# A change to a kernel

A Trainium2 kernel in raw Bass. Each change is traced through the code before it is run; then its result is given, and at the end why.

## The inputs

From the reference program:

~~~python
kernel_name = 'mk_vit_tower_d2_tok_img1024_r4_d17c4e'
~~~

The reference program's inputs, by name, type and shape:

~~~text
x: float32 [16, 3, 96, 96]
L0_tok_W: float32 [256, 768]
L0_tok_b: float32 [256]
L0_tok_cls_token: float32 [1, 1, 256]
L0_tok_pos_embed: float32 [1, 37, 256]
L0_attn_W_kv: float32 [256, 64]
L0_attn_g_kv: float32 [64]
L0_attn_W_kdec: float32 [64, 256]
L0_attn_W_vdec: float32 [64, 256]
L0_attn_W_q: float32 [256, 128]
L0_attn_W_qdec: float32 [128, 256]
L0_attn_W_krope: float32 [256, 512]
L0_attn_W_qrope: float32 [128, 512]
L0_attn_W_o: float32 [256, 256]
L0_ffn_shared_up: float32 [1, 256, 1024]
L0_ffn_shared_down: float32 [1, 1024, 256]
L0_ffn_routed_up: float32 [8, 256, 1024]
L0_ffn_routed_down: float32 [8, 1024, 256]
L0_ffn_router_w: float32 [256, 8]
L1_attn_w_in: float32 [256, 256]
L1_attn_w_x: float32 [256, 96]
L1_attn_w_dt: float32 [64, 256]
L1_attn_b_dt: float32 [256]
L1_attn_A_log: float32 [256, 16]
L1_attn_Dp: float32 [256]
L1_ffn_gate_weight: float32 [64, 256]
L1_ffn_e_bias: float32 [64]
L1_ffn_w1: float32 [64, 128, 256]
L1_ffn_w2: float32 [64, 256, 128]
L1_ffn_w3: float32 [64, 128, 256]
L1_ffn_shared_gate: float32 [256, 256]
L1_ffn_shared_up: float32 [256, 256]
L1_ffn_shared_down: float32 [256, 256]
~~~

## The kernel

This version passes the check below. Parts that the changes do not touch are left out, as marked.

~~~python
from contextlib import ExitStack
import numpy as np
import concourse.bass as bass
from concourse import mybir
F32 = mybir.dt.float32
BF16 = mybir.dt.bfloat16
ALU = mybir.AluOpType
ACT = mybir.ActivationFunctionType
AX = mybir.AxisListType
P = 128
B = 16
T = 37
NT = B * T
# ... lines 14 to 21 left out
NH, HD, RD = 16, 16, 32
R_KV, R_Q = 64, 128
SCALE = float(HD + RD) ** -0.5
IMGS = 3
GR = IMGS * T
GROUPS = [(g * GR, min(GR, NT - g * GR)) for g in range(-(-NT // GR))]
NG = len(GROUPS)
MASKED = -1e30
PROBS = 4
SCR_ROPE = 16 * NT + NG * NH * 32 + 2 * NT + 2 * NT + 4 * P
# ... lines 32 to 73 left out
def vit_tower(nc, A, out):
    ctx = ExitStack()
    with ctx:
        def sb(name, shape, dt=F32):
            return ctx.enter_context(nc.sbuf_tensor(name, shape, dt))
        def sem(name):
            return ctx.enter_context(nc.semaphore(name))
        PS = ctx.enter_context(nc.psum_tensor("PS", [P, 8, 512], F32))
# ... lines 82 to 89 left out
        ident = sb("ident", [P, P])
# ... lines 91 to 93 left out
        maskb = sb("maskb", [GR, 4, GR], BF16)
        before = sb("before", [P, 8, 8])
# ... lines 96 to 139 left out
        (qk, vpad, OT, kvn, qc, wkac, rt) = views(
            (P, (2, 4, 2, NT)), (GR, (NG, NH, 32)), (P, (2, NT)), (R_KV, (NT,)), (P, (NT,)), (R_KV, (4, P)),
            (P, (2, 4, NT)))
        rope_at = SCR_ROPE
        prob = scratch[0:GR, rope_at:rope_at + PROBS * 8 * GR].rearrange("p (b h n) -> p b h n", b=PROBS, h=8)
        probT = scratch[0:GR, rope_at + PROBS * 8 * GR:rope_at + (PROBS + 4) * 8 * GR].rearrange("p (b h n) -> p b h n", b=4, h=8)
        assert rope_at + (PROBS + 4) * 8 * GR <= SCR
# ... lines 147 to 157 left out
        mx = sb("mx", [GR, NH])
        rsum = sb("rsum", [GR, 2, NH])
# ... lines 160 to 205 left out
            (32 + NS, (NT,)), (NS, (NT,)), (NS, (NT,)), (96, (NT,)),
            (P, (BA, NT)), (P, (STATES, 2, NT)), (P, (RING, NT)), (P, (2, NT)), (P, (CROWS, NT)))
        rows_c = nc.dram_tensor("rows_c", (NS, NT), F32, kind="Internal").ap()
        inp3 = sb("inp3", [96, NT], BF16)
        a_neg = sb("a_neg", [P, 2, NS])
        zerosb = sb("zerosb", [P, 512], BF16)
        w1s = sb("w1s", [P, SLOTS1, W1C])
        (silu_g, hT1, posm1, xe1, xeT1, ysp, hTs, sgs, acc_sb) = views(
            (P, (2, FIRST)), (P, (SLOTS1, NT)), (P, (NTILE, NR1 + 1)), (P, (2, 2, XGW)), (P, (2, 2 * MC)), (P, (2, D)),
            (P, (2, MC)), (P, (2, MC)), (P, (2, NTILE, D)))
        wsp = w0dn[:, :, :, :].rearrange("p s f d -> p (s f d)")[:, 0:GROUP * W1C].rearrange("p (q w) -> p q w", q=GROUP)
        oh = sb("oh", [P, 2, NTILE, MC], BF16)
        iota1 = sb("iota1", [P, TS])
        negslot = sb("negslot", [P, 1])
        tokens = sb("tokens", [P, NTILE + 1, 3], BF16)
        found = sb("found", [P, 2])
        idx_nxt = sb("idx_nxt", [P, 2], mybir.dt.uint32)
        idx_cur = sb("idx_cur", [P, 2, 2], mybir.dt.uint32)
        gate_cur = sb("gate_cur", [P, 2])
        xg = nc.dram_tensor("xg", (XROWS, XGW), F32, kind="Internal").ap()
        acc = [nc.dram_tensor(f"acc{q}", (XROWS, D), F32, kind="Internal").ap() for q in range(2)]
        scores = sb("scores", [P, NTILE, NR1])
        sfc = sb("sfc", [P, NTILE, NR1])
# ... lines 229 to 234 stand in the diff
        gates1 = sb("gates1", [P, NTILE, NR1 + 2])
        validb = sb("validb", [P, NTILE], BF16)
        early_b = sb("early_b", [P, NTILE, 3], BF16)
        upto = sb("upto", [NR1, NR1])
        place = sb("place", [NR1, NS1])
        numbers = sb("numbers", [NR1, 3])
        kept = sb("kept", [NR1, 1])
        dense = sb("dense", [NR1, 3])
        active = sb("active", [NR1, 4])
        rank_n = sb("rank_n", [NR1, 4])
        onehot = sb("onehot", [NR1, NLIST])
        sums_f = sb("sums_f", [1, 6])
        loops_f = sb("loops_f", [1, 4])
        counts = sb("counts", [1, 2])
        lists = sb("lists", [1, LM_AT + 1], mybir.dt.int32)
        patch_in = [sem(f"patch_in{k}") for k in range(KP)]
        pos_in = sem("pos_in")
        attn_in = sem("attn_in")
        attn2_in = sem("attn2_in")
        route_in = sem("route_in")
        scan_in = sem("scan_in")
        embed_mm = sem("embed_mm")
        dve_step = sem("dve_step")
        act_step = sem("act_step")
        var_ready = sem("var_ready")
        std_ready = sem("std_ready")
        shift_ready, xn_ready, xn_act = sem("shift_ready"), sem("xn_ready"), sem("xn_act")
        xT_mm = sem("xT_mm")
        xT_lo = sem("xT_lo")
        xT_hi = sem("xT_hi")
        sq_rms_ready, rrms_qc_ready, kvrow_kvn_ready = (
            sem(n) for n in ("sq_rms_ready", "rrms_qc_ready", "kvrow_kvn_ready"))
        kvq_mm = sem("kvq_mm")
        rope_mm, rope_read, rope_done = sem("rope_mm"), sem("rope_read"), sem("rope_done")
# ... lines 269 to 275 stand in the diff
        route0_mm, route0_step, r0_exp = sem("route0_mm"), sem("route0_step"), sem("r0_exp")
        up_in = [sem(f"up_in{s}") for s in range(SLOTS0 + 1)]
        dn_in = [sem(f"dn_in{s}") for s in range(SLOTS0 + 1)]
        dve_zeroed = sem("dve_zeroed")
        tail_ready = sem("tail_ready")
        items_ready, slots_ready, sorted_out = sem("items_ready"), sem("slots_ready"), sem("sorted_out")
        xe_in = [sem(f"xe_in{s}") for s in range(SLOTS0)]
        y_out = [sem(f"y_out{s}") for s in range(SLOTS0)]
        yg_in = [[sem(f"yg_in{k}_{t}") for t in range(NTILE)] for k in range(K0)]
        pool_passed = sem("pool_passed")
        xeT_mm, xeT_ready = sem("xeT_mm"), sem("xeT_ready")
        yT_ready, yback_mm = sem("yT_ready"), sem("yback_mm")
        up_mm, gelu_done, y_mm, y_taken = sem("up_mm"), sem("gelu_done"), sem("y_mm"), sem("y_taken")
        late_mm = sem("late_mm")
        u_mm = sem("u_mm")
        dtw_mm, dtw_ready = sem("dtw_mm"), sem("dtw_ready")
        bc_mm, b_c_ready = sem("bc_mm"), sem("b_c_ready")
        inp_part, inp_rest = sem("inp_part"), sem("inp_rest")
        rows_out, cb_in = sem("rows_out"), [sem(f"cb_in{q}") for q in range(2)]
        sp_taken_max = sem("sp_taken_max")
        dt_mm, sp_abs, sp_ln = sem("dt_mm"), sem("sp_abs"), sem("sp_ln")
        spexp_ready = sem("spexp_ready")
        dt_ready, dtu_ready, a_exp, a_ring_ready = sem("dt_ready"), sem("dtu_ready"), sem("a_exp"), sem("a_ring_ready")
        g_mm, inp_ready, du_ready = sem("g_mm"), sem("inp_ready"), sem("du_ready")
# ... lines 300 to 326 left out
        YT_PARTS = ((0, 3 * P), (3 * P, NT - 3 * P))
# ... lines 328 to 370 left out
        def _(sp):
# ... lines 372 to 376 left out
            sp.dma_start(ident[:, :], A["ident"]).then_inc(pos_in, 16)
# ... lines 378 to 400 left out
            for s, (a, b) in ((0, (0, part)), (1, (part, part + 3 * P)), (1, (part + 3 * P, 2 * part))):
                sp.dma_start(rows_by_expert[a:b].rearrange("(p r) d -> p r d", p=P),
                             zeros[:, :].unsqueeze(1).broadcast_to([P, (b - a) // P, D])).then_inc(y_out[s], 16)
# ... lines 404 to 435 left out
            sp.dma_start(xg[NT:XROWS, :].rearrange("(p r) d -> p (r d)", r=2).rearrange("p (q w) -> p q w", w=2 * XGW // 4),
                         zeros[0:(XROWS - NT) // 2, 0:2 * XGW // 4].unsqueeze(1).broadcast_to(
# ... lines 438 to 441 left out
            sp.dma_start(cb[:, 0:2, :], rows_c[0:2, :].unsqueeze(0).broadcast_to([P, 2, NT])).then_inc(cb_in[0], 16)
            for n in range(2, NS):
# ... lines 444 to 447 left out
                sp.dma_start(cb[:, n % CROWS, :], rows_c[n].unsqueeze(0).broadcast_to([P, NT])).then_inc(cb_in[n % 2], 16)
# ... lines 449 to 471 left out
            sp.dma_start(xg[4 * P:NT, D:XGW], gates1[0:ROWS[4], 4, :]).then_inc(xg_in, 16)
            def load_experts(i, at, items):
                for s in range(SLOTS1):
                    x = i * 2 + (4 + s)
                    e = load_up(bass.ds(at(i, s), 1), x, s)
                    if items:
                        for q in range(2):
                            load_sparse(i, 2 * s + q)
                    load_down(e, x, s)
            with sp.Fori(0, short) as i:
                load_experts(i, lambda i, s: i * 2 + (HE + s), True)
            with sp.Fori(short, wide) as i:
                load_experts(i, lambda i, s: (i - short) * 2 + (FE + 2 + s), True)
            with sp.Fori(wide, both) as i:
                load_experts(i, lambda i, s: (i - wide) * 2 + (ME + s), True)
            load_experts(both, lambda i, s: mids * 2 + (ME + s), False)
            for q in range(2):
                sp.wait_ge(acc_done[q], both * 32 + 16 * ZEROED)
                sp.dma_start(acc_sb[:, q, 0:4, :], acc[q][0:4 * P, :].rearrange("(p t) d -> p t d", t=4)).then_inc(acc_in[q], 16)
                sp.dma_start(acc_sb[0:ROWS[4], q, 4, :], acc[q][4 * P:NT, :]).then_inc(acc_in[q], 16)
            for t in (4, 0, 2):
                store_rows(sp, t, both)
            sp.wait_ge(out_done, 16 * NTILE)
# ... lines 495 to 500 stand in the diff
            return rt_c if k % 3 == 2 else rt[:, k % 3]
        @block.gpsimd
        def _(pool):
            nc.gpsimd.memset(vpad[:, :, :, :], 0.0).then_inc(pool_zeroed, 1)
            nc.gpsimd.memset(zeros[:, :], 0.0).then_inc(pool_zeroed, 1)
            for k in range(7):
                u, odd = divmod(k, 2)
                m, r = 2 * (u // 2) + odd, rope_buffer(k)
# ... lines 509 to 521 stand in the diff
                for j in range(2):
                    nc.gpsimd.indirect_dma_start(
                        xe[:, s, j * D:(j + 1) * D], None, xrow,
                        bass.IndirectOffsetOnAxis(ap=idx0[:, s, j:j + 1], axis=0)).then_inc(xe_in[s], 16)
            for s in range(SLOTS0):
                pool.wait_ge(y_out[s], ROWS_ZEROED[s])
            pool.wait_ge(items_ready, 2)
            iters0 = pool.value_load(items[0:1, ITERS_AT:ITERS_AT + 1], min_val=2, max_val=PAIRS0 + 1)
            pool.wait_ge(tail_ready, 1)
            before_last = [pool.value_load(items[0:1, BEFORE_LAST + s:BEFORE_LAST + s + 1], min_val=0,
                                           max_val=PAIRS0) for s in range(SLOTS0)]
            pool.wait_ge(xe_in[0], 32)
            pool.wait_ge(up_in[0], 16)
            for t in range(NTILE):
                for k in range(K0):
                    nc.gpsimd.indirect_dma_start(
                        rows_by_expert, bass.IndirectOffsetOnAxis(ap=slots[0:ROWS[t], k, t:t + 1], axis=0),
                        xn[0:ROWS[t], t, :], None).then_inc(sorted_out, 16)
            pool.wait_ge(sorted_out, 16 * NTILE * K0)
            with pool.Fori(0, iters0) as i:
                for s in range(SLOTS0):
                    pool.wait_ge(xeT_mm, i * SLOTS0 + (s + 1))
                    pool.dma_start(xe[:, s, :].rearrange("p (j d) -> p j d", j=2),
                                   by_expert[i * SLOTS0 + (SLOTS0 + s)].rearrange("j p d -> p j d")).then_inc(xe_in[s], 16)
# ... lines 546 to 562 left out
            for q in range(2):
                for z in range(ZEROED):
                    pool.dma_start(acc[q][3 * P * z:3 * P * (z + 1), :].rearrange("(p r) d -> p r d", r=3),
                                   zeros[:, :].unsqueeze(1).broadcast_to([P, 3, D])).then_inc(acc_done[q], 16)
# ... lines 567 to 613 left out
        def _(act):
            steps = [0]
            def link(ins):
                steps[0] += 1
                ins.then_inc(act_step, 1)
                act.wait_ge(act_step, steps[0])
            def layernorm(l):
# ... lines 621 to 630 left out
                nc.scalar.copy(xT[:, 1, a * P:b * P], PS[:, XT_BANK[l] + 1, 0:(b - a) * P]).then_inc(xT_hi, 1)
            layernorm(0)
            for t in range(NTILE):
                act.wait_ge(kvq_mm, t + 1)
                nc.scalar.activation(kvsq[:, t, :], PS[:, KV_BANK[t], 0:R_KV], ACT.Square,
                                     accum_out=ssq[:, t:t + 1]).then_inc(sq_rms_ready, 1)
            act.wait_ge(sq_rms_ready, NTILE)
            nc.scalar.activation(rms[:, :], ssq[:, :], ACT.Sqrt, bias=RMS_EPS, scale=1.0 / R_KV).then_inc(sq_rms_ready, 1)
            act.wait_ge(rrms_qc_ready, 1)
            for t in range(NTILE):
                nc.scalar.activation(kvrow[:, t, :], PS[:, KV_BANK[t], 0:R_KV], ACT.Copy,
                                     scale=rrms[:, t:t + 1]).then_inc(kvrow_kvn_ready, 1)
            act.wait_ge(kvq_mm, NTILE + 2)
            nc.scalar.activation(kvn, PS[0:R_KV, 4:6, :].rearrange("p b n -> p (b n)")[:, 0:NT], ACT.Copy,
                                 scale=g_kv[:, 0:1]).then_inc(kvrow_kvn_ready, 1)
            act.wait_ge(pool_zeroed, 1)
            def v_of(i, g0, n, rows):
                src = PS[0:rows, V_BANK[i], (g0 % 2) * D:(g0 % 2 + n) * D].rearrange("p (g q r j d) -> p r (g q) j d", g=n, q=2, r=2, j=4)
                dst = vpad[0:rows, g0:g0 + n].rearrange("p g (q r j) c -> p r (g q) j c", q=2, r=2, j=4)
                for r in range(2):
                    last = nc.scalar.copy(dst[:, r, :, :, HD * r:HD * (r + 1)], src[:, r])
                return last
            def keep_v(i):
                act.wait_ge(v_mm, i + 1)
                if i < NG // 2 - 1:
                    v_of(i, 2 * i, 2, GR).then_inc(v_ready, 1)
                else:
# ... lines 658 to 675 stand in the diff
                p = prob[0:rows, u % PROBS, :, 0:rows]
                act.wait_ge(s_shift, u // 2 + 1)
                nc.scalar.activation(p, p, ACT.Exp).then_inc(exp_ready, 1)
            def keep_transposed(u, qs=(0, 1)):
                g, x = divmod(u, 2)
                rows = GROUPS[g][1]
                if g >= 2:
                    act.wait_ge(pv_mm, g - 1)
                for q in qs:
                    k = 2 * u + q
                    act.wait_ge(pt_mm, k + 1)
                    nc.scalar.copy(probT[0:rows, u % 4, 4 * q:4 * q + 4, 0:rows],
                                   PS[0:rows, 4 + k % 2, 0:4 * GR].rearrange("p (c n) -> p c n", c=4)[:, :, 0:rows]).then_inc(pt_ready[q], 1)
# ... lines 689 to 696 stand in the diff
                    keep_v(1)
                    keep_v(2)
                if g:
                    keep_transposed(2 * g - 1, (0,))
                exps(2 * g + 1)
                if g >= 2:
                    keep_output(g - 2)
                if g == NG - 1:
                    nc.scalar.activation(rms[:, :], ssq[:, :], ACT.Sqrt, bias=RMS_EPS, scale=1.0 / R_KV)
                keep_transposed(2 * g)
            keep_output(NG - 2)
            keep_transposed(2 * NG - 1, (0,))
            keep_output(NG - 1)
            layernorm(1)
            act.wait_ge(route0_step, 1)
            nc.scalar.activation(lg0[:, :, :], lg0[:, :, :], ACT.Exp).then_inc(r0_exp, 1)
            act.wait_ge(dtw_mm, 2)
            act.wait_ge(dve_zeroed, 2)
            nc.scalar.copy(dtlow_w[:, :], PS[0:R_DT, 5, 0:D]).then_inc(dtw_ready, 1)
            for w in range(2):
                last = nc.scalar.copy(bc_w[:, :, 32 * w:32 * w + NS],
                                      PS[:, 5, D:D + 4 * NS].rearrange("p (k w n) -> p k w n", k=2, w=2)[:, :, w, :])
            last.then_inc(dtw_ready, 1)
# ... lines 720 to 738 left out
            nc.scalar.copy(dt_w[:, :, :].rearrange("p k n -> p (k n)"), PS[:, 5, :]).then_inc(dtw_ready, 1)
# ... lines 740 to 755 left out
            for n in range(NS):
                for c in range(2):
# ... lines 758 to 765 left out
                    if k == 0:
                        act.wait_ge(bc_mm, 1)
                        for m in range(2):
                            nc.scalar.copy(bT[32 * m:32 * m + NS, 0:HALF], PS[64 * m:64 * m + NS, 4 + m, 0:HALF]).then_inc(b_c_ready, 1)
                if n == 0:
                    for m in range(2):
                        nc.scalar.copy(cT[:, half(m)], PS[64 * m + 32:64 * m + 32 + NS, 4 + m, 0:HALF]).then_inc(b_c_ready, 1)
                    act.wait_ge(inp_ready, 2)
                    nc.scalar.copy(inp3[0:NS, :], inpT).then_inc(inp_part, 1)
                if n == 1:
                    act.wait_ge(inp_rest, 1)
                    nc.scalar.copy(inp3[32:32 + NS, :], rest[32:32 + NS, :]).then_inc(inp_part, 1)
                if n == 2:
                    act.wait_ge(inp_rest, 2)
                    nc.scalar.copy(inp3[64:64 + NS, :], rest[64:64 + NS, :]).then_inc(inp_part, 1)
            nc.scalar.activation(rms[:, :], ssq[:, :], ACT.Sqrt, bias=RMS_EPS, scale=1.0 / R_KV)
            act.wait_ge(yT_mm, PATCHED + 1)
            for p, (c0, width) in enumerate(YT_PARTS):
                nc.scalar.copy(du[:, 0, c0:c0 + width], PS[:, 4 + p, 0:width]).then_inc(lower_kept, 1)
            act.wait_ge(yT_mm, PATCHED + 2)
            nc.scalar.copy(du[:, 1, 0:YT_PARTS[0][1]], PS[:, 6, 0:YT_PARTS[0][1]]).then_inc(upper_kept[0], 1)
            layernorm(3)
            nc.scalar.activation(rms[:, :], ssq[:, :], ACT.Sigmoid)
            for p, (a, b) in enumerate(ROUTER_PARTS):
                n, rows = ((2, P), (1, ROWS[4]))[p]
                act.wait_ge(xn_ready, 3 * 3 + 2 + p)
                nc.scalar.copy(h[0:rows, 4 * p:4 * p + n, :].rearrange("p t d -> p (t d)"),
# ... lines 793 to 796 left out
            def silu_part(x, part, bank, n, c0, width):
                act.wait_ge(gu_mm, x * 2 + n)
                return nc.scalar.activation(silu_g[:, part, 0:width], PS[:, bank, 0:width], ACT.Silu)
            def silu_of(x, halves=(0, 1), parts=PARTS1):
                for n in halves:
                    c0, width = parts[n]
                    silu_part(x, n, 2 * n, n + 1, c0, width).then_inc(silu_ready, 1)
            def silu_of_first(x, s):
                silu_part(x, s, 2 * s, 2, 0, FIRST).then_inc(silu_ready, 2)
            def keep_items(hh, q):
                act.wait_ge(t_mm, hh * 2 + (q + 1))
                nc.scalar.copy(xeT1[:, q, :], PS[:, 6 + q, 0:2 * MC]).then_inc(xeT1_ready, 1)
# ... lines 809 to 846 left out
        def _(dve):
# ... lines 848 to 853 left out
            def link(ins):
                step(ins)
                settle()
            def layernorm(l, last_tile, first_of_last=None):
# ... lines 858 to 865 left out
                link(nc.vector.reciprocal(rstd[:, a:b], std[:, a:b]))
# ... lines 867 to 876 left out
                def normalize_last():
                    dve.wait_ge(std_ready, 2 * l + 2)
                    link(nc.vector.reciprocal(rstd[:, b:NTILE], std[:, b:NTILE]))
# ... lines 880 to 892 left out
            def rank_of(score):
                sj = score.unsqueeze(2).broadcast_to([P, NTILE, 8, 8])
                se = score.unsqueeze(3).broadcast_to([P, NTILE, 8, 8])
                step(nc.vector.tensor_tensor(cmp_gt[:, :, :, :], sj, se, ALU.is_gt))
                link(nc.vector.tensor_tensor(cmp_eq[:, :, :, :], sj, se, ALU.is_equal))
                link(nc.vector.tensor_tensor(cmp_eq[:, :, :, :].rearrange("p t e j -> p t (e j)"),
                                             cmp_eq[:, :, :, :].rearrange("p t e j -> p t (e j)"),
                                             before[:, :, :].rearrange("p e j -> p (e j)").unsqueeze(1).broadcast_to([P, NTILE, 64]),
                                             ALU.mult))
                link(nc.vector.tensor_tensor(cmp_gt[:, :, :, :], cmp_gt[:, :, :, :], cmp_eq[:, :, :, :], ALU.add))
                link(nc.vector.tensor_reduce(rank[:, :, :], cmp_gt[:, :, :, :], AX.X, ALU.add))
# ... lines 904 to 921 left out
            step(nc.vector.memset(rsum[:, :, :], 0.0))
            dve.wait_ge(sq_rms_ready, NTILE + 1)
            settle()
            nc.vector.reciprocal(rrms[:, :], rms[:, :]).then_inc(rrms_qc_ready, 1)
# ... lines 926 to 929 left out
            def rope_product(k, j, bank, tab):
                return nc.vector.tensor_tensor(
                    rope_buffer(k)[:, j, :].rearrange("p (n b t) -> p n b t", n=2, t=T),
                    PS[:, bank:bank + 2, 0:HALF].rearrange("p n (b t) -> p n b t", t=T),
                    (ropet if k % 4 >= 2 else ropeq)[:, tab, :].unsqueeze(1).unsqueeze(1).broadcast_to([P, 2, 8, T]), ALU.mult)
# ... lines 935 to 938 left out
                    dve.wait_ge(rope_mm, tile + 1)
                    if part == 0:
                        for odd in range(2):
                            k = 2 * unit + odd
                            if k >= 3:
                                dve.wait_ge(rope_done, k - 2)
                            rope_product(k, 1, bank, 2 + odd)
                            last = rope_product(k, 2, bank, 4 + odd)
                    else:
                        odd = part - 1
                        rope_product(2 * unit + odd, 0, bank, odd)
                        last = rope_product(2 * unit + odd, 3, bank, 2 + odd)
                    last.then_inc(rope_read, 1)
            dve.wait_ge(rope_read, 12)
            r = rope_buffer(7)
            nc.vector.tensor_tensor(qk[:, 1, 3, 0, :], r[:, 0, :], r[:, 1, :], ALU.subtract)
            nc.vector.tensor_tensor(qk[:, 1, 3, 1, :], r[:, 2, :], r[:, 3, :], ALU.add).then_inc(rope_add, 1)
            def scores_in(g, a, b):
                rows = GROUPS[g][1]
                return PS[0:rows, a:b, 0:4 * GR].rearrange("p j (m n) -> p j m n", m=4)[:, :, :, 0:rows]
            def shift_scores(g):
                rows = GROUPS[g][1]
                u = 2 * g + 1
# ... lines 962 to 967 stand in the diff
                link(nc.vector.tensor_reduce(m8, scores_in(g, 2, 4), AX.X, ALU.max, negate=True))
                if u >= PROBS:
# ... lines 970 to 985 stand in the diff
                                        ALU.add).then_inc(h_attn, 1)
                dve.wait_ge(h_attn, t + 1)
                step(nc.vector.bn_stats(stats[:, t, :], h[:, t, :]))
            def keep_transposed(u):
                g, x = divmod(u, 2)
                rows = GROUPS[g][1]
                if g >= 2:
                    dve.wait_ge(pv_mm, g - 1)
                dve.wait_ge(pt_mm, 2 * u + 2)
                nc.vector.tensor_copy(probT[0:rows, u % 4, 4:8, 0:rows],
                                      PS[0:rows, 5, 0:4 * GR].rearrange("p (c n) -> p c n", c=4)[:, :, 0:rows]).then_inc(pt_ready[1], 1)
            for g in range(NG):
# ... lines 998 to 1008 stand in the diff
            dve.wait_ge(route0_mm, 1)
            logits = PS[:, 7, 0:NTILE * 8].rearrange("p (t e) -> p t e", t=NTILE)
            def over_e(v, n=8):
                return v[:, :].unsqueeze(2).broadcast_to([P, NTILE, n])
            link(nc.vector.tensor_reduce(r5[:, :], logits, AX.X, ALU.max))
            nc.vector.tensor_tensor(lg0[:, :, :], logits, over_e(r5), ALU.subtract).then_inc(route0_step, 1)
            dve.wait_ge(r0_exp, 1)
            link(nc.vector.tensor_reduce(r5[:, :], lg0[:, :, :], AX.X, ALU.add))
            link(nc.vector.reciprocal(r5[:, :], r5[:, :]))
            link(nc.vector.tensor_tensor(p0[:, :, :], lg0[:, :, :], over_e(r5), ALU.mult))
            dve.wait_ge(route_in, 11 * 16)
            rank_of(p0[:, :, :])
            nc.vector.scalar_tensor_tensor(chosen0b[:, :, :], rank[:, :, :], float(K0), over_e(validb), ALU.is_lt,
                                           ALU.mult).then_inc(route0_step, 1)
            for tiles in EARLY:
                a, b = tiles[0], tiles[-1] + 1
                nc.vector.tensor_tensor(h[:, a:b, :], h[:, a:b, :], xn[:, a:b, :], ALU.add).then_inc(y_taken, 1)
            step(nc.vector.tensor_tensor(h[:, LATE[0]:NTILE, :], h[:, LATE[0]:NTILE, :], xn[:, LATE[0]:NTILE, :], ALU.add))
            step(nc.vector.memset(ones16[:, :], 1.0))
            dve.wait_ge(route0_mm, 2)
            earlier0 = PS[:, 7, 64:64 + NTILE * 8].rearrange("p (t e) -> p t e", t=NTILE)
            tokens_of = PS[:, 7, 112:120]
            step(nc.vector.tensor_scalar(sized[:, 0, :], tokens_of, float(TSS), None, ALU.is_gt))
# ... lines 1032 to 1035 left out
            link(nc.vector.tensor_tensor(nitems2[:, :, :], sized[:, :, :],
                                         nitems[:, :].unsqueeze(1).broadcast_to([P, 2, 8]), ALU.mult))
# ... lines 1038 to 1041 left out
            step(nc.vector.tensor_tensor(place2[:, :, :],
                                         place[0:1, 0:ITEMS0].rearrange("p (i s) -> p s i", s=SLOTS0)[:, 0:1, :].broadcast_to([1, 2, PAIRS0]),
                                         upto_items[0:1, :, 7:8].broadcast_to([1, 2, PAIRS0]), ALU.is_le))
            link(nc.vector.tensor_scalar(first_row[:, :, :], first_slot[:, :, :], float(TS), 1.0, ALU.mult, ALU.add))
            step(nc.vector.tensor_reduce(counts[:, 0:2], place2[:, :, :], AX.X, ALU.add))
            link(nc.vector.tensor_tensor(first_row[:, :, :], first_row[:, :, :], sized[:, :, :], ALU.mult))
            link(nc.vector.tensor_tensor(first_row[:, 0, :], first_row[:, 0, :], first_row[:, 1, :], ALU.add))
            link(nc.vector.tensor_tensor(slot_of[:, :, :], earlier0,
                                         first_row[:, 0:1, :].broadcast_to([P, NTILE, 8]), ALU.add))
# ... lines 1051 to 1060 left out
            link(nc.vector.tensor_reduce(slot_in[:, :, :], in_reach[:, :, :, :], AX.X, ALU.add))
# ... lines 1062 to 1064 left out
            def match_slots(s):
                nc.vector.tensor_tensor(oh0[:, s, :, :], iota1[:, :].unsqueeze(1).broadcast_to([P, NTILE, TS]),
                                        slot_in[:, s, :].unsqueeze(2).broadcast_to([P, NTILE, TS]),
                                        ALU.is_equal).then_inc(route0_step, 1)
            def rows_of_slots(s):
                dve.wait_ge(route0_mm, 3 + s)
                link(nc.vector.tensor_reduce(found0[:, s, :], PS[0:HS, 7, 128 + 4 * s:132 + 4 * s].rearrange("p (j c) -> p j c", j=2),
                                             AX.X, ALU.add))
                nc.vector.tensor_scalar(idx0[:, s, :], found0[:, s, :], float(NT - 1), None, ALU.min).then_inc(slots_ready, 1)
            match_slots(0)
            step(nc.vector.tensor_tensor(item_cmp[:, 0:SLOTS0, :], flat_upto[0:1, :].unsqueeze(1).broadcast_to([1, SLOTS0, 16]),
                                         place[0:1, 0:SLOTS0].unsqueeze(2).broadcast_to([1, SLOTS0, 16]), ALU.is_lt))
            settle()
            link(nc.vector.tensor_reduce(item_e[:, 0:SLOTS0], item_cmp[:, 0:SLOTS0, :], AX.X, ALU.add))
# ... lines 1079 to 1085 left out
            link(nc.vector.tensor_tensor(item_cmp[:, :, :], flat_upto[0:1, :].unsqueeze(1).broadcast_to([1, NIT0, 16]),
                                         place[0:1, 0:NIT0].unsqueeze(2).broadcast_to([1, NIT0, 16]), ALU.is_lt))
            step(nc.vector.tensor_scalar(big_f[:, :], counts[:, 0:1], 1.0, None, ALU.max))
            link(nc.vector.tensor_reduce(item_e[:, :], item_cmp[:, :, :], AX.X, ALU.add))
# ... lines 1090 to 1097 left out
            link(nc.vector.tensor_reduce(counts[:, 0:1], last_first[:, :], AX.X, ALU.max))
            link(nc.vector.tensor_scalar(cmp_items[:, :, :], place[0:1, 0:ITEMS0].rearrange("p (i s) -> p s i", s=SLOTS0),
                                         counts[:, 0:1], None, ALU.is_le))
            link(nc.vector.tensor_reduce(before_last_f[:, :], cmp_items[:, :, :], AX.X, ALU.add))
            nc.vector.tensor_copy(items[:, BEFORE_LAST:BEFORE_LAST + SLOTS0], before_last_f[:, :]).then_inc(tail_ready, 1)
            for k in range(K0):
                link(nc.vector.tensor_tensor(rank[:, :, :], slot_of[:, :, :],
                                             slots8[:, :, k:k + 1].broadcast_to([P, NTILE, 8]), ALU.is_equal))
                link(nc.vector.tensor_tensor(rank[:, :, :], rank[:, :, :], p0[:, :, :], ALU.mult))
                link(nc.vector.tensor_reduce(gate_k[:, k, :], rank[:, :, :], AX.X, ALU.add))
# ... lines 1108 to 1227 left out
            for x in (slice(c0, c0 + width) for c0, width in YT_PARTS):
                nc.vector.tensor_tensor(hc[:, 3 + (NS - 1) % 3, x], hs[:, (NS - 1) % STATES, 1, x], cb[:, (NS - 1) % CROWS, x],
                                        ALU.mult).then_inc(hc_ready, 1)
            c0, width = YT_PARTS[1]
            dve.wait_ge(yT_mm, PATCHED + 3)
            nc.vector.tensor_copy(du[:, 1, c0:c0 + width], PS[:, 7, 0:width]).then_inc(upper_kept[1], 1)
# ... lines 1234 to 1244 left out
            def hidden(x, slot, halves=(0, 1), parts=PARTS1):
                for n in halves:
                    c0, width = parts[n]
                    dve.wait_ge(silu_ready, x * 2 + (n + 1))
                    nc.vector.tensor_tensor(hT1[:, slot, c0:c0 + width], silu_g[:, n, 0:width], PS[:, 2 * n + 1, 0:width],
# ... lines 1250 to 1269 left out
            for p, (a, b) in enumerate(ROUTER_PARTS):
                dve.wait_ge(sig_ready, p + 1)
                link(nc.vector.tensor_tensor(sfc[:, a:b, :], scores[:, a:b, :],
                                             e_bias[:, :].unsqueeze(1).broadcast_to([P, b - a, NR1]), ALU.add))
                for t in range(a, b):
                    for g in range(NGRP):
                        step(nc.vector.max(top8g[:, t * NGRP + g, :], sfc[:, t, 8 * g:8 * g + 8]))
# ... lines 1277 to 1288 left out
            link(nc.vector.tensor_tensor(tmp[:, :, :].rearrange("p t (g e) -> p (t g) e", g=NGRP),
                                         sfc[:, :, :].rearrange("p t (g e) -> p (t g) e", g=NGRP),
                                         gscore[:, :, :].rearrange("p t g -> p (t g)").unsqueeze(2).broadcast_to([P, NTILE * NGRP, 8]),
                                         ALU.mult))
            for t in range(NTILE):
                step(nc.vector.max(top8[:, t, :], tmp[:, t, :]))
            settle()
            for t in range(NTILE):
                step(nc.vector.match_replace(tmp[:, t, :], top8[:, t, :], tmp[:, t, :], REMOVED))
            settle()
            nc.vector.tensor_scalar(chosenb[:, :, :], tmp[:, :, :], REMOVED, None, ALU.is_equal).then_inc(choice_ready, 1)
# ... lines 1300 to 1328 left out
            for k, n in enumerate((NDS // 2, NDM // 2, NDF // 2, NS1 // GROUP)):
                step(nc.vector.tensor_reduce(sums_f[:, k:k + 1], PS[0:1, 7, at:at + n], AX.X, ALU.add))
# ... lines 1331 to 1344 left out
            link(nc.vector.scalar_tensor_tensor(scores[:, :, :], tmp[:, :, :], REMOVED, scores[:, :, :], ALU.is_equal, ALU.mult))
            link(nc.vector.tensor_reduce(r5[:, :], scores[:, :, :], AX.X, ALU.add))
            link(nc.vector.tensor_scalar(r5[:, :], r5[:, :], 1e-20, None, ALU.add))
            link(nc.vector.reciprocal(r5[:, :], r5[:, :]))
# ... lines 1349 to 1356 left out
            step(nc.vector.scalar_tensor_tensor(chosen[:, :, :], tmp[:, :, :], REMOVED, over_e(validb, NR1), ALU.is_equal, ALU.mult))
# ... lines 1358 to 1365 left out
            def match_items(at, hh):
                for q in range(2):
# ... lines 1368 to 1370 left out
                    nc.vector.tensor_tensor(
                        oh[:, q, :, :], iota1[:, 0:MC].unsqueeze(1).broadcast_to([P, NTILE, MC]),
                        posm1[:, :, bass.ds(col, 1)].broadcast_to([P, NTILE, MC]), ALU.is_equal).then_inc(oh_ready, 1)
            def rows_of_items(n, bank=5):
                dve.wait_ge(l_mm, n)
                got = PS[:, bank, 0:6].rearrange("p (q c) -> p q c", q=2)
                nc.vector.tensor_reduce(found[:, :], got[:, :, 0:2], AX.X, ALU.add).then_inc(row_steps, 1)
# ... lines 1378 to 1463 left out
        def _(pe):
# ... lines 1465 to 1468 left out
            def transpose_xn(l, tiles, fill=0):
                for t in tiles:
                    xn_landed(pe, l, t)
                    for c in range(2):
                        bank, at = (XT_BANK[l] + c, t) if t < NTILE - 1 else (XT_BANK[l] + 2, c)
                        last = nc.tensor.transpose(PS[:, bank, at * P:(at + 1) * P],
                                                   xn[:, t, c * P:(c + 1) * P], ident[:, :])
# ... lines 1476 to 1509 left out
            for t in range(NTILE):
                pe.wait_ge(kvrow_kvn_ready, t + 1)
                last = nc.tensor.transpose(PS[0:R_KV, 4 + t // 4, (t % 4) * P:(t % 4 + 1) * P], kvrow[:, t, :], ident[:, :])
# ... lines 1513 to 1534 left out
            def scores_start(g, quads=(0, 1, 2, 3)):
                rows = GROUPS[g][1]
                for j in quads:
                    mm(PS[0:rows, score_bank(g, j), 0:4 * GR].rearrange("p (m n) -> p m n", m=4)[:, :, 0:rows], identb[0:rows, 0:rows],
                       maskb[0:rows, :, 0:rows], start=True, stop=False)
            def scores_of(g, m):
                c0, rows = GROUPS[g]
                for ab in range(2):
                    for j in range(4):
                        r = slice(32 * j, 32 * j + 32)
                        last = mm(PS[0:rows, score_bank(g, j), m * GR:m * GR + rows], qk[r, 0, m, ab, c0:c0 + rows], qk[r, 1, m, ab, c0:c0 + rows],
                                  start=False, stop=m == 3 and ab == 1)
                return last
            def next_scores(g):
# ... lines 1549 to 1551 left out
                pe.wait_ge(exp_ready, 3 * g - 2)
# ... lines 1553 to 1555 left out
                if not other:
                    pe.wait_ge(exp_ready, 3 * g - 1)
                    scores_start(g, (1,))
                for m in range(4):
                    last = scores_of(g, m)
                last.then_inc(s_mm, 1)
            pe.wait_ge(rope_read, 10)
            scores_start(0)
            for m in range(2):
                pe.wait_ge(rope_done, 3 + m)
                scores_of(0, m)
            def make_v(i):
                for g in (2 * i, 2 * i + 1):
                    c0, rows = GROUPS[g]
                    last = mm(PS[0:rows, V_BANK[i], (g % 2) * D:(g % 2 + 1) * D], kvn[:, c0:c0 + rows], wvdec[:, :],
                              start=True, stop=True)
                last.then_inc(v_mm, 1)
            pe.wait_ge(rope_read, 11)
            make_v(0)
            pe.wait_ge(rope_done, 7)
            scores_of(0, 2)
            pe.wait_ge(rope_add, 1)
            scores_of(0, 3).then_inc(s_mm, 1)
            make_v(1)
            pe.wait_ge(rope_read, 12)
# ... lines 1581 to 1587 stand in the diff
                        pe.wait_ge(pt_ready[q], u)
                    for y in range(4):
                        last = nc.tensor.transpose(PS[0:rows, 4 + k % 2, y * GR:y * GR + rows], prob[0:rows, u % PROBS, 4 * q + y, 0:rows],
                                                   ident[0:rows, 0:rows])
                    last.then_inc(pt_mm, 1)
            def times_v(g):
# ... lines 1594 to 1599 stand in the diff
                    for j in range(4):
                        last = mm(PS[32 * j:32 * j + 32, 7, (m // 2) * GR:(m // 2) * GR + rows], vpad[0:rows, g, 4 * m + j, :],
                                  probT[0:rows, (2 * g + j // 2) % 4, 4 * (j % 2) + m, 0:rows], start=m % 2 == 0, stop=m % 2 == 1)
                last.then_inc(pv_mm, 1)
            def project_out(t):
                pe.wait_ge(o_ready, t + 2)
                if t < 3:
                    if t:
                        pe.wait_ge(h_attn, t)
                else:
                    pe.wait_ge(exp_ready, 3 * NG - 1)
                for m in range(2):
                    last = mm(PS[0:ROWS[t], WO_BANK[t], 0:D], OT[:, m, t * P:t * P + ROWS[t]], wo[:, m, :], start=m == 0, stop=m == 1)
                last.then_inc(wo_mm, 1)
            def scan_low_weights():
                for e in range(2):
                    last = mm(PS[0:R_DT, 5, 0:D], w_x[:, e, 0:R_DT], w_inT[:, e, :], start=e == 0, stop=e == 1)
                last.then_inc(dtw_mm, 1)
            def scan_bc_weights():
                for k in range(2):
                    for e in range(2):
                        last = mm(PS[:, 5, D + k * 2 * NS:D + (k + 1) * 2 * NS], w_inT[:, e, k * P:(k + 1) * P], w_x[:, e, R_DT:R_DT + 2 * NS],
                                  start=e == 0, stop=e == 1)
                last.then_inc(dtw_mm, 1)
# ... lines 1624 to 1629 left out
            for g in range(NG):
                if g + 1 < NG:
# ... lines 1632 to 1645 left out
            times_v(NG - 1)
# ... lines 1647 to 1688 left out
            def transpose_item(s, width):
                for j, n in enumerate(PART[width]):
                    for c in range(2):
                        last = nc.tensor.transpose(PS[:, 7, c * TS + j * HS:c * TS + j * HS + n],
                                                   xe[0:n, s, j * D + c * P:j * D + (c + 1) * P], ident[0:n, 0:n])
# ... lines 1694 to 1711 left out
            def rows_back(i, s):
                pe.wait_ge(y_taken, i * SLOTS0 + (2 * NE + s))
                pe.wait_ge(yT_ready, i * (SLOTS0 * 2) + (2 * s + 2))
                for c in range(2):
                    for j, n in enumerate(PART[TS]):
                        last = nc.tensor.transpose(PS[0:n, 6, j * D + c * P:j * D + (c + 1) * P],
                                                   yT[:, c, j * HS:j * HS + n], ident[:, :])
# ... lines 1719 to 1795 left out
            def add_to_yT(src, c, parts=(0, 1), start=False):
                for p in parts:
                    c0, width = YT_PARTS[p]
                    last = mm(PS[:, 4 + 2 * c + p, 0:width], ident[:, :], src[:, c0:c0 + width], start=start, stop=True,
                              skip_group_check=True)
                return last
            def add_h(c):
                for p, tiles in enumerate(((0, 1, 2), (3, 4))):
                    for t in tiles:
                        at = t * P - YT_PARTS[p][0]
                        mm(PS[:, 4 + 2 * c + p, at:at + ROWS[t]], h[0:ROWS[t], t, c * P:(c + 1) * P], ident[0:ROWS[t], 0:ROWS[t]],
                           start=False, stop=True, skip_group_check=True)
            def y_rows(c, tiles):
                for t in tiles:
                    last = nc.tensor.transpose(PS[0:ROWS[t], t // 2, (t % 2) * D + c * P:(t % 2) * D + (c + 1) * P],
                                               du[:, c, t * P:t * P + ROWS[t]], ident[:, :])
# ... lines 1812 to 1874 left out
            def expert_up_part(s, n, j, bank=None, done=1, parts=PARTS1, steps=(0, 1)):
                c0, width = parts[n]
                for c in steps:
                    w = (2 * j + c) * F1
                    last = mm(PS[:, (2 * n if bank is None else bank) + j, 0:width], w1s[:, s, w:w + F1], xT[:, c, c0:c0 + width],
# ... lines 1880 to 1939 left out
            def transpose_rows(hh, s, q):
                pe.wait_ge(xe1_in[q], hh * 16 + 16)
                pe.wait_ge(ysp_ready, hh * 2 + (q + 1))
                for c in range(2):
                    last = nc.tensor.transpose(PS[:, 6 + q, c * MC:(c + 1) * MC], xe1[:, s, q, c * P:(c + 1) * P], ident[:, :])
# ... lines 1945 to 2031 left out
def shape_constants():
    bf = np.dtype("bfloat16")
    f = np.float32
    r = np.arange(GR)
# ... lines 2036 to 2050 left out
    before = np.broadcast_to(np.tril(np.ones((8, 8), f), -1), (P, 8, 8))
# ... lines 2052 to 2061 left out
    return dict(validb=valid.astype(bf), upto=np.triu(np.ones((NR1, NR1), f)),
                early_b=np.stack([valid, early, middle], 2).astype(bf),
                place=np.ascontiguousarray(np.broadcast_to(np.arange(1, NS1 + 1, dtype=f), (NR1, NS1))),
                iota1=np.ascontiguousarray(np.broadcast_to(np.arange(1, TS + 1, dtype=f), (P, TS))),
                negslot=-(NT + np.arange(MC, dtype=f)).reshape(P, 1), tokens=tokens.astype(bf),
                numbers=np.stack([e, e + 1, np.ones(NR1, f)], 1),
                ident=np.eye(P, dtype=f), identb=np.eye(P, dtype=f).astype(bf),
                onesb=np.ones((P, P), bf), upperb=np.triu(np.ones((P, P), f), 1).astype(bf),
                maskb=np.ascontiguousarray(np.broadcast_to(np.where(ok, 0.0, MASKED).astype(f)[:, None, :], (GR, 4, GR))).astype(bf),
# ... lines 2071 to 2074 left out
def head_quads(w, a, b, at):
    o = np.zeros((w.shape[0], 4, 4, 32), w.dtype)
    w4 = w.reshape(w.shape[0], 4, 4, w.shape[1] // NH)
# ... lines 2078 to 2084 left out
def kernel(**inputs):
    import concourse.bacc as bacc
    from concourse.bass_utils import run_bass_kernel_spmd
    I = {k: np.asarray(v) for k, v in inputs.items()}
# ... lines 2089 to 2100 left out
    a["wo"] = I["L0_attn_W_o"].reshape(2, 2, 4, HD, D).transpose(2, 1, 3, 0, 4).reshape(P, 2, D)
    a["wvdec"] = I["L0_attn_W_vdec"]
    a["wkac"] = head_quads(I["L0_attn_W_kdec"], 0, HD, 0)
# ... lines 2104 to 2107 left out
    a["wqa"] = head_quads(I["L0_attn_W_qdec"], 0, HD, 0) + head_quads(qr, 0, 16, 16)
# ... lines 2109 to 2122 left out
    a["e_bias"] = np.broadcast_to(I["L1_ffn_e_bias"], (P, NR1))
# ... lines 2124 to 2141 left out
~~~

## The check

Each version is built for the chip and then run in the instruction-level simulator with its race detector on. The run must end, and the outputs must be finite and agree with the reference within bounds. A version can fail by a data race, a semaphore race, a deadlock, NaN or inf, wrong values, a read of memory that it has not written, or a refusal by the build. The simulator fills memory that was never written with NaN and refuses most reads of bytes that still belong to an earlier tile. The race detector takes semaphore waits and drains, with what follows from them, as order. Queue order serves between TensorE's matmuls and transposes, except in the row-tile case below; on another engine it does not order a compute instruction's write after an earlier compute instruction's read, whatever the distance. It also counts as data races, when nothing orders them, two engines on one PSUM bank and 32-partition quadrant, reads included; two matmuls from different row tiles of one tiling mode into one bank and quadrant; and two Pool instructions in which different Q7 cores both read or both write the same 16 partitions, the cores being counted from each operand's start partition. A wait on an engine's compute instruction covers its earlier compute instructions. Most reads of SBUF or PSUM bytes last written under another tensor's name are refused, padding included.

## Change 1, to the kernel above

~~~diff
--- before.py
+++ after.py
@@ -229,6 +229,7 @@
         top8g = sb("top8g", [P, NTILE * NGRP, 8])
         gscore = sb("gscore", [P, NTILE, NGRP])
         tmp = sb("tmp", [P, NTILE, NR1])
+        rinv = [a[0:GR, 0:4, :].rearrange("p t e -> p (t e)") for a in (sfc, tmp)]
         top8 = sb("top8", [P, NTILE, 8])
         chosen = sb("chosen", [P, NTILE, NR1])
         chosenb = sb("chosenb", [P, NTILE, NR1], BF16)
@@ -269,7 +270,7 @@
         v_mm, v_ready, pool_zeroed = sem("v_mm"), sem("v_ready"), sem("pool_zeroed")
         s_mm, s_shift, max_ready = sem("s_mm"), sem("s_shift"), sem("max_ready")
         exp_ready, rope_add = sem("exp_ready"), sem("rope_add")
-        sums_ready, p_ready = sem("sums_ready"), sem("p_ready")
+        sums_ready, o_copied = sem("sums_ready"), sem("o_copied")
         pt_mm, pt_ready = sem("pt_mm"), [sem(f"pt_ready{q}") for q in range(2)]
         pv_mm, o_ready, wo_mm = sem("pv_mm"), sem("o_ready"), sem("wo_mm")
         h_attn = sem("h_attn")
@@ -495,6 +496,8 @@
         KV_BANK = (0, 6, 7, 5, 1)
         WO_BANK = (6, 6, 6, 0, 1)
         V_BANK = (4, 5, 7)
+        def parts_of_7(q, rows):
+            return PS[:, 7, q * GR:(q + 2) * GR].rearrange("p (m n) -> p m n", m=2)[:, :, 0:rows]
         def score_bank(g, j):
             return 6 if j == 1 and g in (1, 3) else j
         def rope_buffer(k):
@@ -509,13 +512,6 @@
                 pool.wait_ge(rope_read, 3 * u + 2 + odd)
                 nc.gpsimd.tensor_tensor(qk[:, u % 2, m, 0, :], r[:, 0, :], r[:, 1, :], ALU.subtract)
                 nc.gpsimd.tensor_tensor(qk[:, u % 2, m, 1, :], r[:, 2, :], r[:, 3, :], ALU.add).then_inc(rope_done, 1)
-            for u in range(2 * NG):
-                g, x = divmod(u, 2)
-                rows = GROUPS[g][1]
-                pool.wait_ge(sums_ready, u + 1)
-                nc.gpsimd.tensor_tensor(prob[0:rows, u % PROBS, :, 0:rows], prob[0:rows, u % PROBS, :, 0:rows],
-                                        rsum[0:rows, g % 2, 8 * x:8 * x + 8].unsqueeze(2).broadcast_to([rows, 8, rows]),
-                                        ALU.mult).then_inc(p_ready, 1)
             pool.wait_ge(xg_in, ROWS_IN)
             for s in range(SLOTS0):
                 pool.wait_ge(slots_ready, 2 + s)
@@ -658,18 +654,21 @@
                     v_of(i, 2 * i, 1, GR)
                     v_of(i, 2 * i + 1, 1, GROUPS[-1][1]).then_inc(v_ready, 1)
             keep_v(0)
+            def sum_at(i):
+                j, m = divmod(i, 4)
+                return 8 * (m // 2) + 2 * j + m % 2
             def exps_of_heads(g):
                 rows = GROUPS[g][1]
                 if 2 * g >= PROBS:
                     act.wait_ge(pt_mm, 2 * (2 * g - PROBS) + 2)
-                    act.wait_ge(p_ready, 2 * (g - 2) + 1)
+                    act.wait_ge(sums_ready, g - 1)
                 for j in range(2):
                     act.wait_ge(max_ready, 2 * g + j + 1)
                     for i in range(4 * j, 4 * j + 4):
                         last = nc.scalar.activation(prob[0:rows, (2 * g) % PROBS, i, 0:rows],
                                                     PS[0:rows, score_bank(g, j), (i % 4) * GR:(i % 4) * GR + rows], ACT.Exp,
                                                     bias=mx[0:rows, i:i + 1],
-                                                    accum_out=rsum[0:rows, g % 2, i:i + 1])
+                                                    accum_out=rsum[0:rows, g % 2, sum_at(i):sum_at(i) + 1])
                     last.then_inc(exp_ready, 1)
             def exps(u):
                 rows = GROUPS[u // 2][1]
@@ -689,8 +688,7 @@
             def keep_output(g):
                 c0, rows = GROUPS[g]
                 act.wait_ge(pv_mm, g + 1)
-                nc.scalar.copy(OT[:, :, c0:c0 + rows],
-                               PS[:, 7, 0:2 * GR].rearrange("p (m n) -> p m n", m=2)[:, :, 0:rows]).then_inc(o_ready, 1)
+                nc.scalar.copy(OT[:, :, c0:c0 + rows], parts_of_7(0, rows)).then_inc(o_copied, 1)
             for g in range(NG):
                 exps_of_heads(g)
                 if g == 0:
@@ -962,6 +960,8 @@
                 dve.wait_ge(s_mm, g + 1)
                 for j in range(2):
                     bank = score_bank(g, j)
+                    if j and g:
+                        dve.wait_ge(exp_ready, 3 * g - 1)
                     nc.vector.tensor_reduce(mx[0:rows, 4 * j:4 * j + 4], scores_in(g, bank, bank + 1)[:, 0], AX.X, ALU.max,
                                             negate=True).then_inc(max_ready, 1)
                 m8 = mx[0:rows, 8:16].rearrange("p (j m) -> p j m", j=2)
@@ -970,16 +970,21 @@
                     dve.wait_ge(pt_mm, 2 * (u - PROBS) + 2)
                 nc.vector.tensor_tensor(prob[0:rows, u % PROBS, :, 0:rows].rearrange("p (j m) n -> p j m n", j=2), scores_in(g, 2, 4),
                                         m8.unsqueeze(3).broadcast_to([rows, 2, 4, rows]), ALU.add).then_inc(s_shift, 1)
-            def invert_sums(u):
-                g, x = divmod(u, 2)
+            def invert_sums(g):
                 rows = GROUPS[g][1]
-                rs = rsum[0:rows, g % 2, 8 * x:8 * x + 8]
-                dve.wait_ge(exp_ready, 3 * g + 2 + x)
-                if x:
-                    if g >= 2:
-                        dve.wait_ge(p_ready, u - 3)
-                    link(nc.vector.tensor_reduce(rs, prob[0:rows, u % PROBS, :, 0:rows], AX.X, ALU.add))
-                nc.vector.reciprocal(rs, rs).then_inc(sums_ready, 1)
+                dve.wait_ge(exp_ready, 3 * g + 3)
+                link(nc.vector.tensor_reduce(rsum[0:rows, g % 2, :].rearrange("p (q j r) -> p j q r", q=2, j=4)[:, 2:4],
+                                             prob[0:rows, (2 * g + 1) % PROBS, :, 0:rows].rearrange("p (j q r) n -> p j q r n", j=2, q=2),
+                                             AX.X, ALU.add))
+                if g >= 2:
+                    dve.wait_ge(pv_mm, g - 1)
+                nc.vector.reciprocal(rinv[g % 2][0:rows, :].rearrange("p (n d) -> p n d", d=HD),
+                                     rsum[0:rows, g % 2, :].unsqueeze(2).broadcast_to([rows, NH, HD])).then_inc(sums_ready, 1)
+            def norm_output(g):
+                c0, rows = GROUPS[g]
+                dve.wait_ge(o_copied, g + 1)
+                nc.vector.tensor_tensor(OT[:, :, c0:c0 + rows], OT[:, :, c0:c0 + rows], parts_of_7(2, rows),
+                                        ALU.mult).then_inc(o_ready, 1)
             def add_attention(t):
                 dve.wait_ge(wo_mm, t + 1)
                 nc.vector.tensor_tensor(h[0:ROWS[t], t, :], PS[0:ROWS[t], WO_BANK[t], 0:D], h[0:ROWS[t], t, :],
@@ -998,11 +1003,15 @@
                 shift_scores(g)
                 if g:
                     keep_transposed(2 * g - 1)
-                invert_sums(2 * g)
+                    invert_sums(g - 1)
+                if g >= 2:
+                    norm_output(g - 2)
                 if g >= 4:
                     add_attention(g - 4)
-                invert_sums(2 * g + 1)
             keep_transposed(2 * NG - 1)
+            invert_sums(NG - 1)
+            norm_output(NG - 2)
+            norm_output(NG - 1)
             for t in range(NG - 4, NTILE - 1):
                 add_attention(t)
             layernorm(1, lambda: add_attention(NTILE - 1))
@@ -1581,7 +1590,7 @@
             make_v(2)
             def transpose_p(u):
                 rows = GROUPS[u // 2][1]
-                pe.wait_ge(p_ready, u + 1)
+                pe.wait_ge(exp_ready, 3 * (u // 2) + 2 + u % 2)
                 for q in range(2):
                     k = 2 * u + q
                     if k >= 2:
@@ -1594,6 +1603,11 @@
                 rows = GROUPS[g][1]
                 if g:
                     pe.wait_ge(o_ready, g)
+                pe.wait_ge(sums_ready, g + 1)
+                for q in range(2):
+                    nc.tensor.transpose(PS[:, 7, (2 + q) * GR:(2 + q) * GR + rows],
+                                        rinv[g % 2][0:rows, q * P:(q + 1) * P],
+                                        ident[0:rows, 0:rows])
                 for q in range(2):
                     pe.wait_ge(pt_ready[q], 2 * g + 2)
                 for m in range(4):
~~~

### Trace

1. Hunks in order.
- `rinv`: two views of `sfc` and `tmp`, rows 0:GR, four tiles flattened.
- Semaphores: `p_ready` goes, `o_copied` comes.
- `parts_of_7(q, rows)`: two GR-wide pieces of bank 7.
- Pool: the multiply of `prob` by `rsum` is removed.
- ACT `exps_of_heads`: waits `sums_ready` g-1; sums go to `sum_at(i)`.
- ACT `keep_output`: increments `o_copied`.
- DVE `shift_scores`: new wait `exp_ready` 3g-1 before the second max.
- DVE `invert_sums(g)`: per group, writes `rinv[g%2]`. `norm_output(g)`: scales `OT`, increments `o_ready`.
- DVE loop and tail reordered.
- PE `transpose_p`: waits `exp_ready`. `times_v`: waits `sums_ready` and transposes `rinv` into bank 7.

2. Sizes. GR = 3*37 = 111, NT = 592, so NG = 6 and the last group has 37 rows. The transposes write bank 7 columns 222 to 444, under 512. They read 256 columns of `rinv`, which needs 4*NR1 = 256, NR1 = 64. The value of NR1 is in left-out lines; `upto` of [NR1, NR1] and groups of 8 allow 64, and nothing printed contradicts it.

3. Do the sums land on the right head? `times_v` puts head (j, m) at partitions 32j, and V fills columns 16r with r = m%2, in column block m//2. A row of the result is thus 32j+16r+d. `rinv` column n*16+d after the transpose of half q sits at (n-8q)*16+d, so n must be 8q+2j+r. `sum_at(5)`: j=1, m=1 gives 3, and 8*0+2+1 = 3 is right. For the odd unit, `"p (q j r) -> p j q r"` with `[:, 2:4]` picks 4..7 and 12..15, while the input splits i as (j q r), matching `4 * (j % 2) + m`. The halves do not overlap: `sum_at` covers 0..3 and 8..11. Normalising after P·V is the same arithmetic.

4. Operand legality. The `tensor_reduce` input has four free dims (j q r n), output three. The Trainium skill's SBUF page describes an operand as one start address with a 4-D list of step and count pairs, with partitions counted apart, so four free dims fit that form. `norm_output` has one PSUM input and one SBUF input; the PSUM page allows at most one from PSUM. The transposes take fp32 data and fp32 `ident[0:rows, 0:rows]`, output [128, rows]. Legal.

5. Bank 7 before `times_v(0)`. `V_BANK[2]` = 7, and ACT reads it in `keep_v(2)`. The old `times_v` reached bank 7 only after `pt_ready`; the transposes now stand before that wait. Can they overwrite V? PE waits `sums_ready` 1. DVE gives it after `exp_ready` 3, which is `exps(1)`, issued on ACT after `keep_v(2)`. A wait covers earlier ACT instructions, so the read is finished.

6. Bank 7 later. `times_v(g)` waits `o_ready` g, which is `norm_output(g-1)`, itself after `o_copied` g. Both readers of group g-1 are done. ACT's read of group g precedes DVE's through `o_copied`, so the two never share the bank at once. Matmuls with `start` clear bits over the bank's quadrant, not data, so the transposed reciprocals survive; the accumulating pairs (m=0,1 then 2,3) each finish before the next clear.

7. `rinv` reuse. Group 2 writes `rinv[0]`, last read by the transposes of `times_v(0)`. `dve.wait_ge(pv_mm, g - 1)` = 1 is signalled by the last matmul of `times_v(0)`. For g=5 the wait is 4, `times_v(3)`. Correct slot. Bytes are written under `sfc`/`tmp` before any read, rows 0:rows only, and read over rows only.

8. `rsum` reuse. ACT at g=2 waits `sums_ready` 1, the reciprocal of group 0. DVE's own reduce of group 2 overwrites what its unlinked reciprocal of group 0 read; is that ordered? It waits `exp_ready` 9, from ACT, which had waited `sums_ready` 1. Ordered through ACT. The reduce to reciprocal path is `link`ed.

9. `mx` reuse. Columns 4:8 are read by ACT up to `exp_ready` 3g-1, now waited on. Columns 0:4 are read up to 3g-2; `next_scores(g)` waits `exp_ready` 3g-2 before `s_mm`, and DVE waits `s_mm`.

10. `prob` reuse. At g=2, u=5 overwrites slot 1: PE readers are covered by `pt_mm` 4, and the DVE reduce of u=1 was in iteration 1 and linked. Even slots: `pt_mm` covers the transposes, and Pool no longer touches them. `transpose_p` waits 3g+2 for even and 3g+3 for odd units, which are the finishing exps. `prob` lies over `rt`; ACT's first write follows `max_ready`, then `s_mm` 1, then `rope_done` 7 and `rope_add`, so the removed Pool loop ordered nothing there. Pool's later gathers still wait `slots_ready`, raised long after attention.

11. Deadlock, middle trip g=3. DVE: `shift_scores(3)`, `keep_transposed(5)`, `invert_sums(2)` (needs `exp_ready` 9 and `pv_mm` 1), `norm_output(1)` (needs `o_copied` 2). ACT gives that in iteration 3 after `exps(7)`, needing `pv_mm` 2. `times_v(1)` needs `o_ready` 1 (DVE iteration 2), `sums_ready` 2 (DVE iteration 2) and `pt_ready` 4, whose q=1 part already came from DVE iteration 2. The new waits add only DVE instructions soon after `keep_transposed(3)`. PE placement in the loop is left out, but these dependencies rise with g.

12. Tail. DVE: `keep_transposed(11)`, `invert_sums(5)` with `pv_mm` 4, `norm_output(4)` with `o_copied` 5. `times_v(4)` needs `o_ready` 4 and `sums_ready` 5, both from DVE iteration 5. Then `times_v(5)` needs `o_ready` 5 and `sums_ready` 6, both given before DVE waits for `o_copied` 6. `add_attention(2)` now follows `norm_output(5)`; `project_out(3)` and `(4)` do not wait on `h_attn`, and `project_out(2)` waits for 2, from iteration 5. No cycle.

13. `project_out`. t=0 reads tokens to 128, groups 0 and 1, `o_ready` 2; t=4 needs 6. Its bank 6 was last read for scores of group 3; `o_ready` 2 comes from `keep_output(1)` in ACT iteration 3, after `exps_of_heads(3)`. Still covered.

14. Weighing. No fault is found. The riskiest new access is the transpose into bank 7 ahead of `pt_ready`; `pe.wait_ge(sums_ready, g + 1)` closes it for the V copy and `pe.wait_ge(o_ready, g)` for later groups. Residual doubt lies in NR1, in the four-dim reduce and in the unseen PE loop. The forecast is a pass.

Verdict before the run: it passes the check (chance of passing: 84 in 100).

### Result

The version passed the check.

## Why change 1 passed

A near version failed with a data race:

~~~text
RaceCondition: Single-core race (core 0)
WRITE(mx) without proper synchronization with prior op READ(mx) which is Activation instruction #24, but this WRITE is only synchronized with Activation instructions through #23.
Prior Instruction I-1500 : ACT Activation wait:S[max_ready]>=2 out=[dt.float32@scratch_set+15868:[[22528, 111], [1, 111]], dt.float32@rsum_set+2:[[32, 111], [1, 1]]] in=[dt.float32@PS_set+512:[[4096, 111], [1, 111]], dt.float32@mx_set+4:[[16, 111], [1, 1]], 1, 0] func=ActivationFunctionType.Exp 
[cut]
~~~

From that version to this one:

~~~diff
--- before.py
+++ after.py
@@ -961,4 +961,6 @@
                 for j in range(2):
                     bank = score_bank(g, j)
+                    if j and g:
+                        dve.wait_ge(exp_ready, 3 * g - 1)
                     nc.vector.tensor_reduce(mx[0:rows, 4 * j:4 * j + 4], scores_in(g, bank, bank + 1)[:, 0], AX.X, ALU.max,
                                             negate=True).then_inc(max_ready, 1)
~~~

Moving the sum inversion made reuse of `mx` fragile. In the old loop, `invert_sums(2 * g)` waited `exp_ready` 3g+2 within iteration g, after `shift_scores(g)`. ACT's reads of `mx` for group g were therefore finished before DVE entered group g+1. Now `invert_sums(g - 1)` runs after `shift_scores(g)`, so that cover is gone.

Columns 0:4 stay ordered: `next_scores(g)` waits `exp_ready` 3g-2 before it raises `s_mm`, on which DVE waits. Columns 4:8 are read until `exp_ready` 3g-1, and PE's printed wait for that value stands under `if not other:`. The new `dve.wait_ge(exp_ready, 3 * g - 1)` supplies it always.

The near version lacks only those two lines. Its message names Activation #24, waiting `max_ready` 2, reading `PS_set+512` and `mx_set+4`: group 0, j=1, i=4, bank 1. The write reaches only #23, likely the last j=0 exp. The message does not print the writer; likely it is the group 1 reduce into 4:8, whose scores lie in bank 6, so PE need not wait for bank 1. For g=1 the added wait is `exp_ready` 2, which covers that read.

The deciding rule, from the check's text, is that an engine may overwrite another's operand only when semaphore waits and drains, with what follows from them, order the write after the read.

On a chip. No chip run of this version is shown, and a pass in the simulator leaves that open.

The trace in hindsight. The forecast was right. Step 9 decided it: columns 4:8 "are read by ACT up to `exp_ready` 3g-1, now waited on". It did not say that the moved `invert_sums` had held this order, and it skipped columns 8:16; step 14 ranked the bank 7 transpose as riskier.

Step 13 is false in "`o_ready` 2 comes from `keep_output(1)`": that copy raises `o_copied` to 2, and `norm_output(1)` on DVE raises `o_ready` to 2 after waiting for it. Its conclusion stands through that link.

Step 2 guessed NR1 = 64, and steps 11 and 12 rested on a left-out PE loop. The pass settles that the build accepts the sizes and the four-dimension reduce and that no deadlock arises in the simulator.

To carry over. When a block that waits on another engine is moved later in a loop, list each buffer its old wait kept safe to overwrite, here `mx`, and check column range by column range that another unconditional wait covers the last read.
